# A change to a kernel

A Trainium2 kernel in raw Bass. Each change is traced through the code before it is run; then its result is given, and at the end why.

## The inputs

From the reference program:

~~~python
kernel_name = 'mk_gnn_preln_d4_gnn_r32_dc3f7c'
~~~

The reference program's inputs, by name, type and shape:

~~~text
x: float32 [50000, 96]
src: int32 [50000]
dst: int32 [50000]
edge_attr_32: float32 [50000, 32]
edge_attr_96: float32 [50000, 96]
edge_weight: float32 [50000]
L0_gnn_Wq: float32 [96, 96]
L0_gnn_bq: float32 [96]
L0_gnn_Wk: float32 [96, 96]
L0_gnn_bk: float32 [96]
L0_gnn_We: float32 [96, 96]
L0_gnn_be: float32 [96]
L0_gnn_Wv: float32 [96, 96]
L0_gnn_bv: float32 [96]
L1_gnn_mW1: float32 [128, 96]
L1_gnn_mb1: float32 [96]
L1_gnn_mW2: float32 [96, 96]
L1_gnn_mb2: float32 [96]
L1_gnn_gW1: float32 [128, 96]
L1_gnn_gb1: float32 [96]
L1_gnn_gW2: float32 [96, 1]
L1_gnn_gb2: float32 [1]
L1_gnn_uW1: float32 [192, 96]
L1_gnn_ub1: float32 [96]
L1_gnn_uW2: float32 [96, 96]
L1_gnn_ub2: float32 [96]
L1_gnn_ln_g: float32 [96]
L1_gnn_ln_b: float32 [96]
L3_gnn_W: float32 [96, 96]
L3_gnn_b: float32 [96]
~~~

## The kernel

This version passes the check below. Parts that the changes do not touch are left out, as marked.

~~~python
from contextlib import ExitStack
import concourse.bass as bass
from concourse import mybir
P = 128
N = 50000
D = 96
HEADS = 8
HD = D // HEADS
ED = 32
CH = -(-N // (P * 8)) * 8
J = 8
NB = CH // J
PAIRS = NB // 2
PER = [PAIRS + 1, PAIRS]
K = 4
HALF = J // 2
OF = [len(range(h, NB, K)) for h in range(K)]
GB = K
ROWS = P * CH
# ... lines 20 to 22 left out
CHS = CH + J
SLOTS = P * CHS
YW = 2 * D + 5
NX = NB + 1
# ... lines 27 to 31 left out
WZ = D + HEADS
# ... lines 33 to 43 left out
    def __init__(self, eng, sem, per_step=0):
        self.eng, self.sem, self.per_step = eng, sem, per_step
        self.first, self.base, self.n = 0, 0, 0
    def loop(self):
        self.first, self.n = self.n, 0
    def step(self, index):
        self.base, self.n = index * self.per_step + self.first, 0
    def add(self, ins):
        ins.then_inc(self.sem, 1)
        self.n += 1
    def settle(self):
        self.eng.wait_ge(self.sem, self.base + self.n)
    def do(self, ins):
        self.add(ins)
        self.settle()
    def end(self):
        assert self.n == self.per_step, (self.n, self.per_step)
# ... lines 61 to 65 left out
    def wait(self, eng, h, count):
        eng.wait_ge(self.pair[h], count + self.base[h])
# ... lines 68 to 70 left out
def after(eng, sem, count):
    if isinstance(count, int) and count < 1:
        return
    eng.wait_ge(sem, count)
# ... lines 75 to 81 left out
    first = 1 - (-max(lags)) // K
    last = (total - 1 + min(min(lags), 0)) // K
# ... lines 84 to 109 left out
def program(nc, x, src, dst, edge_attr_32, edge_attr_96, edge_weight,
            Wq, bq, Wk, bk, We, be, Wv, bv,
            mW1, mb1, mW2, mb2, gW1, gb1, gW2, gb2, uW1, ub1, uW2, ub2, ln_g, ln_b, W3, b3, out):
    V, A, T, G = nc.vector, nc.scalar, nc.tensor, nc.gpsimd
# ... lines 114 to 128 left out
    x3s_t = dram("x3s_t", SLOTS, D)
    y_t = [dram(f"y{k}_t", ROWS + SLOTS, D) for k in range(2)]
    c_t = dram("c_t", SLOTS, D)
    z_t = dram("z_t", ROWS + SLOTS, D)
# ... lines 133 to 136 left out
    with outer:
        def sb(name, shape, dt=F32, ctx=outer):
            return ctx.enter_context(nc.sbuf_tensor(name, shape, dt))
        def ps(name, shape, ctx):
            return ctx.enter_context(nc.psum_tensor(name, shape, F32))
        s_stream = [Stream([nc.alloc_semaphore(name=f"gathered{k}_{h}") for h in range(K)]) for k in range(3)]
# ... lines 143 to 157 left out
        def quad(name):
            return [sem(f"{name}_{h}") for h in range(K)]
        def cols(t, b):
            return t[:, bass.ds(b * J, J)]
        def rows_of(table, first, b):
            return table[first:first + ROWS, :].rearrange("(p j) d -> p j d", p=P)[:, bass.ds(b * J, J), :]
        def slots_of(table, first, b):
            return table[first:first + SLOTS, :].rearrange("(p j) d -> p j d", p=P)[:, bass.ds(b * J, J), :]
# ... lines 166 to 169 left out
        def edges_only(run):
            return lambda b, n, h: None if isinstance(b, int) and b == NB else run(b, n, h)
# ... lines 172 to 183 left out
        ident = sb("ident", [P, P])
        B = sb("B", [P, P])
# ... lines 186 to 189 left out
        kc_e = sb("kc_e", [P, CHS, 5])
        zx = sb("zx", [P, YW])
# ... lines 192 to 196 left out
        scan_s = sb("scan_s", [P, K, J, 3])
        idx_s = sb("idx_s", [P, K, J], I32)
        F = sb("F", [P, WZ])
        Z = sb("Z", [P, WZ])
        s_turn_v, s_turn_p, s_turn_s = (nc.alloc_semaphore(name=f"{e}_turns") for e in ("vector", "pool", "sync"))
# ... lines 202 to 215 left out
        r_all = sb("r_all", [P, 3, D])
# ... lines 217 to 237 left out
        def tiles(b, w):
            return 1 if isinstance(b, int) and b == NB else w
        def half(g, run):
            return edges_only(run) if g else run
        def ln_stats(dve, own, b, xin, st, mv, s_mv, w=J):
# ... lines 243 to 259 left out
        def ln_norm(act, b, xin, to, rn, s_rn, func, w=J):
# ... lines 261 to 273 left out
        def scan_step(dve, own, h, w, g, S, slots=2, s_s=None, done=None):
# ... lines 275 to 287 left out
        with ExitStack() as ph:
# ... lines 289 to 318 left out
            s_iota, s_zero, s_v, s_diag, s_pf = (sem("iotas"), sem("zeros_set"), sem("graph_vector"),
# ... lines 320 to 451 left out
        with ExitStack() as p0:
# ... lines 453 to 462 left out
            s_x, s_g, s_st, s_sh, s_sx = (quad("n0_x_in"), s_stream[0], quad("n0_stored"), quad("n0_h_stored"),
                                          quad("n0_own_stored"))
            s_ix, s_mv, s_sd, s_rn, s_h, s_tp, s_tc, s_kf, s_kd, s_one = map(sem, (
                "n0_rows_set", "n0_stats", "n0_root", "n0_scale", "n0_h_ready", "n0_tp_full", "n0_tp_copied",
                "n0_kv_full", "n0_kv_copied", "n0_ones"))
            s_own1, s_own2, s_kz, s_wf, s_wc = map(sem, (
                "n0_vector_stats", "n0_vector_scale", "n0_pointers_zeroed", "n0_weights_full", "n0_weights_copied"))
            with nc.Block() as block:
                @block.sync
                def _(sp):
                    def load(b, n, h):
                        after(sp, s_h, b - 3)
                        load_padded(sp, xs[:, h, 0], x, x_tail, b, s_x[h])
# ... lines 476 to 501 left out
                    def step(b, n, h):
                        after(pool, s_ix, b + 1)
                        after(pool, s_h, b - 3)
                        pool.wait_ge(s_sx[h], 16 * n)
                        gathers(x, lambda j: xs[:, h, 1, j, :], h, s_g[h])
                        if isinstance(b, int) and b == 0:
                            G.memset(hT[D:D + 1], 1.0).then_inc(s_one, 1)
# ... lines 509 to 534 left out
                def _(act):
                    def slots(b, n, h):
# ... lines 537 to 543 left out
                    def norm(b, n, h):
# ... lines 545 to 547 left out
                        for s in range(2):
                            for j in range(J):
                                c = slice(s * J + j, s * J + j + 1)
                                last = A.activation(hh[:, h, s, j, :], xs[:, h, s, j, :], ACT.Relu,
                                                    scale=rn[:, h, 0, c], bias=rn[:, h, 1, c])
# ... lines 553 to 562 left out
                def _(dve):
# ... lines 564 to 580 left out
                    def scale(b, n, h):
# ... lines 582 to 592 left out
        with ExitStack() as p0:
# ... lines 594 to 611 left out
            pu = [ps(f"d1_pu{g}", [P, 4 * P], p0) for g in range(2)]
# ... lines 613 to 616 left out
            s_te, s_tc, s_eo, s_ee, s_pu, s_ut, s_po, s_hs = map(sems, (
                "d1_te_full", "d1_te_copied", "d1_eo_full", "d1_e_ready", "d1_pu_full", "d1_gelu",
                "d1_po_full", "d1_h_ready"))
            s_sl, s_one, s_mv, s_sd, s_rn, s_ln, s_x2, s_mv2, s_sd2, s_rn2, s_y0 = map(sem, (
                "d1_slots", "d1_ones", "d1_stats", "d1_root", "d1_scale", "d1_ln_ready", "d1_x2_ready", "d1_stats2",
                "d1_root2", "d1_scale2", "d1_y0_ready"))
            s_own1, s_own2, s_own3, s_own4, s_own5 = map(sem, (
                "d1_vector_stats", "d1_vector_scale", "d1_vector_x2", "d1_vector_stats2", "d1_vector_scale2"))
            with nc.Block() as block:
                @block.sync
                def _(sp):
                    def load(b, n, h):
                        after(sp, s_te[0], b - 3)
                        after(sp, s_te[1], b - 3)
                        load_padded(sp, ea[:, h], edge_attr_96, e96_tail, b, s_ea[h])
# ... lines 632 to 642 left out
                    def load_x(b, n, h):
                        after(sp, s_x2, b - 3)
                        load_padded(sp, xs[:, h], x, x_tail, b, s_x[h])
# ... lines 646 to 664 left out
                    def step(b, n, h):
                        after(pool, s_sl, 2 * b + 2)
                        pool.sem_inc(s_turn_p)
                        for j in range(J):
                            G.indirect_dma_start(
                                out=kv_t.rearrange("r (a w) -> (r a) w", w=WP),
                                out_offset=bass.IndirectOffsetOnAxis(ap=idx_s[:, h, j:j + 1], axis=0),
                                in_=seg_s[:, h, j, :], in_offset=None, bounds_check=bound, oob_is_err=False
                            ).then_inc(s_sc[h], 16)
# ... lines 674 to 715 left out
                def _(act):
                    def slots(b, n, h):
# ... lines 718 to 745 left out
                def _(dve):
# ... lines 747 to 756 left out
                    def add(g):
                        def run(b, n, h):
                            c = slice(4 * g, 4 * g + 4)
                            after(dve, s_ln, b - 3)
                            dve.wait_ge(s_h0[h], 16 * (n + 1))
                            after(dve, s_po[g], b + 1)
                            V.tensor_tensor(hs[:, h, c, :], h0[:, h, c, :], po[g][:], ALU.add).then_inc(s_hs[g], 1)
                        return run
# ... lines 765 to 770 left out
                    def scale(b, n, h):
# ... lines 772 to 796 left out
        with ExitStack() as p1:
# ... lines 798 to 802 left out
            g_ = sb("e0_g", [P, K, J, WZ], F32, p1)
            S = sb("e0_S", [P, K, J, WZ], F32, p1)
# ... lines 805 to 808 left out
            xb = sb("e0_xb", [P, 2, J, D], F32, p1)
# ... lines 810 to 822 left out
            pc = qb[0][:, 0:WZ]
            s_hd, s_e, s_x, s_g, s_ss, s_sh = (
                quad("e0_hd_in"), quad("e0_e_in"), quad("e0_x_in"), s_stream[0], quad("e0_sums_stored"),
                quad("e0_h_stored"))
            s_td, s_dc, s_qf, s_qk, s_tp, s_tc, s_uf, s_uc, s_sb, s_su = map(sems, (
                "e0_td_full", "e0_td_copied", "e0_q_full", "e0_q_by_k", "e0_tp_full", "e0_tp_copied", "e0_u_full",
                "e0_u_ready", "e0_xb_stored", "e0_u_stored"))
            s_ix, s_ms, s_pe, s_ke, s_rs, s_sc, s_ex, s_rd, s_s, s_rz, s_ho, s_x1, s_xb, s_mv, s_sd, s_rn, s_h = map(sem, (
# ... lines 831 to 833 left out
            s_own1, s_own2, s_own3, s_own4, s_v, s_cr, s_x0, s_one = map(sem, (
# ... lines 835 to 838 left out
            with nc.Block() as block:
                @block.sync
                def _(sp):
# ... lines 842 to 850 left out
                    def load_x(b, n, h):
                        after(sp, s_x1, b - 3)
                        if isinstance(b, int) and b == K:
                            sp.wait_ge(s_x0, 1)
                        sp.sem_inc(s_turn_s)
                        sp.dma_start(xs[:, h], rows_of(xd_t, 0, b)).then_inc(s_x[h], 16)
# ... lines 857 to 884 left out
                    def step(b, n, h):
                        after(pool, s_ix, b + 1)
                        after(pool, s_rd, b - 3)
                        after(pool, s_pe, b - 3)
                        gathers(kv_t, lambda j: gk[:, h, j, :], h, s_g[h])
# ... lines 890 to 941 left out
                def _(act):
                    def slots(b, n, h):
# ... lines 944 to 987 left out
                def _(dve):
# ... lines 989 to 1026 left out
                    def sums(b, n, h):
# ... lines 1028 to 1049 left out
                    def add(b, n, h):
                        dve.wait_ge(s_x[h], 16 * (n + 1))
                        after(dve, s_h, b - 3)
                        after(dve, s_xb, b - 3)
                        V.tensor_tensor(x1[:, h], ho[:], xs[:, h], ALU.add).then_inc(s_x1, 1)
# ... lines 1055 to 1079 left out
                    def bias(b, n, h):
                        after(dve, s_sb[h % 2], 16 * pairs_before(n, h))
                        w = tiles(b, J)
                        V.tensor_tensor(xb[:, h % 2, 0:w], x1[:, h, 0:w], r_all[:, 1:2, :].to_broadcast([P, w, D]), ALU.add
                                        ).then_inc(s_xb, 1)
                    def scale(b, n, h):
# ... lines 1086 to 1094 left out
        with ExitStack() as p3:
# ... lines 1096 to 1100 left out
            g_ = sb("e1_g", [P, K, J, D], F32, p3)
            S = sb("e1_S", [P, K, J, D], F32, p3)
# ... lines 1103 to 1106 left out
            xb = sb("e1_xb", [P, K, J, D], F32, p3)
# ... lines 1108 to 1120 left out
            pu = ps("e1_pu", [P, 4 * P], p3)
            pv = [ps(f"e1_pv{g}", [P, 4, D], p3) for g in range(2)]
            s_e, s_g, s_ss, s_u, s_h1, s_xb, s_st = (
# ... lines 1124 to 1127 left out
            s_ix, s_ms, s_s, s_tp, s_tc, s_pm, s_pg, s_mt, s_gt = map(sem, (
                "e1_rows_set", "e1_masks_set", "e1_sums", "e1_tp_full", "e1_tp_copied", "e1_pm_full", "e1_pg_full",
                "e1_m_gelu", "e1_g_gelu"))
            s_pr, s_ta, s_ut, s_mv, s_sd, s_rn, s_ln, s_x2, s_mv2, s_sd2, s_rn2, s_y0, s_yn = map(sem, (
                "e1_hidden", "e1_hidden_turned", "e1_hidden_gelu", "e1_stats", "e1_root", "e1_scale", "e1_ln_ready",
                "e1_x2_ready", "e1_stats2", "e1_root2", "e1_scale2", "e1_y0_by_vector", "e1_y0_by_scalar"))
            s_own, s_own2, s_own3, s_own4, s_own5, s_own6, s_one, s_cr, s_v = map(sem, (
                "e1_vector_scan", "e1_vector_stats", "e1_vector_scale", "e1_vector_x2",
                "e1_vector_stats2", "e1_vector_scale2", "e1_ones", "e1_carry", "e1_vector_first"))
            with nc.Block() as block:
                @block.sync
                def _(sp):
                    def load(b, n, h):
                        after(sp, s_tp, 2 * b - 6)
                        load_padded(sp, xe[:, h, :, 0:ED], edge_attr_32, e32_tail, b, s_e[h])
# ... lines 1143 to 1172 left out
                    def step(b, n, h):
                        after(pool, s_ix, b + 1)
                        after(pool, s_tp, 2 * b - 6)
                        gathers(h1_t, lambda j: xe[:, h, j, ED:ED + D], h, s_g[h])
# ... lines 1177 to 1251 left out
                def _(act):
                    def slots(b, n, h):
# ... lines 1254 to 1276 left out
                    def tanh(g):
                        def run(b, n, h):
                            after(act, s_pd[g], b - 3)
                            after(act, s_po[g], b + 1)
                            A.activation(gate[:, h, 4 * g:4 * g + 4, :], po[g][:, :, D:D + 1], ACT.Tanh,
                                         scale=0.5).then_inc(s_th[g], 1)
# ... lines 1283 to 1297 left out
                    def norm2(b, n, h):
                        act.wait_ge(s_st[h], 32 * n)
                        after(act, s_rn2, b + 1)
                        for j in range(tiles(b, HALF)):
                            last = A.activation(y0[:, h, j, :], x2[:, h, j, :], ACT.Relu,
                                                scale=rn2[:, h, 0, j:j + 1], bias=rn2[:, h, 1, j:j + 1])
# ... lines 1304 to 1309 left out
                def _(dve):
# ... lines 1311 to 1326 left out
                    def sums(b, n, h):
# ... lines 1328 to 1348 left out
                    def total(b, n, h):
                        (first_sums if isinstance(b, int) and b == NB else sums)(b, n, h)
                    def add(g):
                        def run(b, n, h):
                            w = tiles(b, 4)
                            c = slice(4 * g, 4 * g + w)
                            after(dve, s_ln, b - 3)
                            dve.wait_ge(s_h1[h], 16 * (n + 1))
                            after(dve, s_pv[g], b + 1)
                            V.tensor_tensor(hs[:, h, c, :], h1[:, h, c, :], pv[g][:, 0:w, :], ALU.add
                                            ).then_inc(s_hs[g], 1)
                        return half(g, run)
# ... lines 1361 to 1367 left out
                    def scale(b, n, h):
# ... lines 1369 to 1426 left out
        with ExitStack() as p5:
            g_ = sb("r0_g", [P, K, J, D], F32, p5)
            yo = sb("r0_yo", [P, K, J, D], F32, p5)
            S = sb("r0_S", [P, 2, J, D], F32, p5)
# ... lines 1431 to 1435 left out
            x3 = sb("d3_x3", [P, K, J, D], F32, p5)
# ... lines 1437 to 1440 left out
            ot = sb("d3_o", [P, K, J, D], F32, p5)
# ... lines 1442 to 1444 left out
            pu = [[ps(f"r0_pu{h}{g}", [P, 4, D], p5) for g in range(2)] for h in range(2)]
            tp = [ps(f"d3_tp{g}", [P, 4 * P], p5) for g in range(2)]
            po = [ps(f"d3_po{g}", [P, 4, D], p5) for g in range(2)]
            pc = pu[1][0][:, 0, :]
            s_g, s_yo, s_cx, s_st, s_xn, s_sz, s_so = (
                s_stream[0], quad("r0_own_in"), quad("r0_start_stored"), quad("r0_stored"), quad("d3_in"),
                quad("d3_z_stored"), quad("d3_out_stored"))
            s_ix, s_ms, s_ck, s_cy, s_cu, s_ss, s_up, s_y, s_own, s_v, s_cr, s_zv, s_zo = map(sem, (
                "r0_rows_set", "r0_masks_set", "r0_start_term", "r0_start_sum", "r0_start_added", "r0_sums", "r0_summed", "r0_values", "r0_vector",
                "r0_vector_first", "r0_carry", "r0_first_values", "r0_first_stored"))
            s_x3, s_xo, s_mv, s_sd, s_rn, s_h, s_tp, s_tc, s_pz, s_z, s_o, s_own1, s_own2 = map(sem, (
# ... lines 1456 to 1459 left out
            with nc.Block() as block:
                @block.sync
                def _(sp):
                    def load(b, n, h):
                        after(sp, s_x3, b - 3)
                        sp.sem_inc(s_turn_s)
                        sp.dma_start(xn[:, h], rows_of(x2n_t, 0, b)).then_inc(s_xn[h], 16)
                        sp.dma_start(yn[:, h], rows_of(y_t[0], 0, b)).then_inc(s_xn[h], 16)
# ... lines 1468 to 1491 left out
                    sp.dma_start(y_t[0][ROWS:ROWS + SLOTS, :].rearrange("(p j) d -> p j d", p=P)[:, CH + 1:CHS, :],
                                 zeros[:, 0:D].unsqueeze(1).to_broadcast([P, J - 1, D])).then_inc(s_zo, 16)
# ... lines 1494 to 1496 left out
                    sp.dma_start(first_slots(y_t[0], ROWS), zs[:]).then_inc(s_zo, 16)
                    sp.wait_ge(s_zo, 32)
                    for h in range(K):
# ... lines 1500 to 1502 left out
                        sp.wait_ge(s_so[h], 48 * OF[h])
# ... lines 1504 to 1507 left out
                    def step(b, n, h):
                        after(pool, s_ix, b + 1)
                        after(pool, s_ss, b - 3)
                        gathers(y_t[1], lambda j: g_[:, h, j, :], h, s_g[h])
                    skewed(pool, (0, step))
                @block.tensor
                def _(pe):
                    def start(b, n, h):
                        after(pe, s_cy, b + 1)
                        after(pe, s_y, b - 1)
                        for g in range(2):
                            last = T.matmul(pu[h % 2][g][:], ident[:], cy[:, h % 2, 4 * g:4 * g + 4, :],
                                            start=True, stop=False)
                        last.then_inc(s_cu, 1)
                    def add(b, n, h):
                        after(pe, s_ss, b + 1)
                        for g in range(2):
                            last = T.matmul(pu[h % 2][g][:], ident[:], S[:, h % 2, 4 * g:4 * g + 4, :], start=False, stop=True)
                        last.then_inc(s_up, 1)
                    def turn(b, n, h):
                        after(pe, s_h, b + 1)
                        for g in range(2):
# ... lines 1530 to 1532 left out
                            last.then_inc(s_tp, 1)
                    def product(b, n, h):
                        for g in range(2):
# ... lines 1536 to 1540 left out
                            last.then_inc(s_pz, 1)
                    skewed(pe, (-1, product), (-2, turn), (1, start), (1, add))
                    pe.wait_ge(s_y, NB - 1)
                    T.matmul(pc[:], B[:], S[:, (NB - 1) % 2, J - 1, :], start=True, stop=True).then_inc(s_cr, 1)
                @block.scalar
                def _(act):
                    def slots(b, n, h):
                        gather_rows(act, n, h, row_e, b, s_ix, s_g)
                        after(act, s_ss, b - 3)
                        A.copy(scan_s[:, h], cols(scan, b)).then_inc(s_ms, 1)
# ... lines 1551 to 1557 left out
                    def value(b, n, h):
                        act.wait_ge(s_st[h], 16 * n)
                        after(act, s_up, b + 1)
                        for j in range(J):
                            last = A.activation(ys[:, h, j, :], pu[h % 2][j // 4][:, j % 4, :], ACT.Copy,
                                                scale=cols(kc_e, b)[:, j, 0:1])
                        last.then_inc(s_y, 1)
                    def norm(b, n, h):
                        after(act, s_tp, 2 * b - 2)
                        ln_norm(act, b, x3[:, h], h3[:, h % 2], rn[:, h], s_rn, ACT.Relu).then_inc(s_h, 1)
                    def turned(b, n, h):
                        after(act, s_pz, 2 * b - 2)
                        for g in range(2):
                            after(act, s_tp, 2 * b + 1 + g)
                            A.copy(hT[:, h % 2, g, :], tp[g][0:D, :]).then_inc(s_tc, 1)
                    def copy(b, n, h):
                        act.wait_ge(s_sz[h], 16 * n)
                        after(act, s_o, b - 3)
                        for g in range(2):
                            after(act, s_pz, 2 * b + 1 + g)
                            A.copy(zt[:, h, 4 * g:4 * g + 4, :], po[g][:]).then_inc(s_z, 1)
# ... lines 1579 to 1584 left out
                def _(dve):
# ... lines 1586 to 1589 left out
                    def sums(b, n, h):
                        own.step(b)
                        after(dve, s_ms, b + 1)
                        after(dve, s_up, b - 1)
                        s_g.wait(dve, h, 16 * J * (n + 1))
                        scan_step(dve, own, h, D, g_[:, h], S, 2, s_ss, b + 1)
                        own.end()
                    def add(b, n, h):
                        dve.wait_ge(s_xn[h], 32 * (n + 1))
                        after(dve, s_h, b - 3)
                        after(dve, s_xo, b - 3)
                        V.tensor_tensor(x3[:, h], xn[:, h], yn[:, h], ALU.add).then_inc(s_x3, 1)
                        after(dve, s_x3, b + 1)
                        after(dve, s_rn, b - 3)
                        ln_stats(dve, own1, b, x3[:, h], st, mv[:, h], s_mv)
                    def scale(b, n, h):
# ... lines 1606 to 1608 left out
                    def bias(b, n, h):
                        after(dve, s_o, b - 3)
                        V.tensor_tensor(xo[:, h], x3[:, h], r_all[:, 2:3, :].to_broadcast([P, J, D]), ALU.add
                                        ).then_inc(s_xo, 1)
# ... lines 1613 to 1616 left out
                    def finish(b, n, h):
                        after(dve, s_xo, b + 1)
                        after(dve, s_z, 2 * b + 2)
                        dve.wait_ge(s_so[h], 48 * n)
                        V.tensor_tensor(ot[:, h], zt[:, h], xo[:, h], ALU.add).then_inc(s_o, 1)
# ... lines 1622 to 1626 left out
        with ExitStack() as p6:
            H = sb("H", [P, CH, D], F32, p6)
            g_ = sb("r_g", [P, GB, J, D], F32, p6)
            cs = sb("r_c", [P, K, J, D], F32, p6)
            S = sb("r_S", [P, 2, J, D], F32, p6)
            pu = [[ps(f"r_pu{h}{g}", [P, 4, D], p6) for g in range(2)] for h in range(2)]
            pc = ps("r_pc", [P, D], p6)
            p_end = ps("r_pe", [P, D], p6)
            s_v, s_ix, s_g, s_up, s_s, s_st, s_ss = (sem("r_vector"), sem("r_rows_set"), s_stream[2],
                                                     sem("r_summed"), sem("r_values"), sem("r_stored"), sem("r_sums"))
            s_c, s_h = quad("r_start_loaded"), quad("r_values_loaded")
            s_end = [sem(f"r_last_gathered_{k}") for k in range(2)]
            s_pu, s_pv = sem("r_last_parts_summed"), sem("r_last_parts_scaled")
            LB = NB - 1
            LEFT = 16 * len(s_end)
            s_cr, s_z, s_zo, s_fv = (sem("r_carry"), sem("r_first_values"), sem("r_first_stored"),
                                     sem("r_vector_first"))
# ... lines 1644 to 1667 left out
            with nc.Block() as block:
                @block.sync
                def _(sp):
                    def one(r, odd):
                        to = y_t[1 - odd]
                        def load(b, n, h):
                            if isinstance(r, int) and r == 0:
                                sp.dma_start(cols(H, b), slots_of(y_t[0], ROWS, b)).then_inc(s_h[h], 16)
                            after(sp, s_up, r * NB + b - 3)
                            sp.sem_inc(s_turn_s)
                            sp.dma_start(cs[:, h], slots_of(c_t, 0, b)).then_inc(s_c[h], 16)
                        def store(b, n, h):
                            if is_last(b):
                                after(sp, s_pv, r + 1)
                                sp.sem_inc(s_turn_s)
# ... lines 1683 to 1685 left out
                                sp.sem_inc(s_turn_s)
# ... lines 1687 to 1690 left out
                            sp.sem_inc(s_turn_s)
                            sp.dma_start(slots_of(to, ROWS, b), cols(H, b)).then_inc(s_st, 16)
                        after(sp, s_up, r * NB)
                        sp.sem_inc(s_turn_s)
                        skewed(sp, (1, store), (-3, load))
                        after(sp, s_z, r + 1)
                        sp.dma_start(first_slots(to, ROWS), zs[:]).then_inc(s_zo, 16)
# ... lines 1698 to 1702 left out
                def _(pool):
                    def one(r, odd):
                        after(pool, s_st, 16 * (NB + 1) * r)
                        after(pool, s_zo, 16 * r)
                        pool.sem_inc(s_turn_p)
                        def step(b, n, h):
# ... lines 1709 to 1713 left out
                            G.sem_inc(s_turn_p)
# ... lines 1715 to 1722 left out
                def _(pe):
                    def one(r, odd):
                        def start(b, n, h):
                            if isinstance(r, int) and r == 0:
                                pe.wait_ge(s_h[h], 16 * (n + 1))
                            pe.wait_ge(s_c[h], 16 * (r * OF[h] + n + 1))
                            after(pe, s_s, r * NB + b - 1)
                            parts = [(pu[h % 2][0][:], slice(0, 4)), (pu[h % 2][1][:], slice(4, 8))]
                            if is_last(b):
                                parts[1:] = [(pu[h % 2][1][:, 0:3, :], slice(4, 7)), (p_end[:], slice(7, 8))]
                            for to, c in parts:
                                T.matmul(to, ident[:], cols(H, b)[:, c, :], start=True, stop=False)
                                T.matmul(to, ident[:], cs[:, h, c, :], start=False, stop=False)
                        def add(b, n, h):
                            if is_last(b):
# ... lines 1738 to 1744 left out
                                T.matmul(pc[:], B[:], S[:, h % 2, J - 1, :], start=True, stop=True).then_inc(s_cr, 1)
                                T.matmul(p_end[:], ident[:], S[:, h % 2, J - 1, :], start=False, stop=True
                                         ).then_inc(s_up, 1)
# ... lines 1748 to 1752 left out
                            last.then_inc(s_up, 1)
# ... lines 1754 to 1757 left out
                def _(act):
                    def one(r, odd):
                        def slots(b, n, h):
                            s_g.wait(act, h, gathered(r, n, h))
                            A.copy(idx_s[:, h, :], cols(row_e, b)).then_inc(s_ix, 1)
                            after(act, s_ss, r * NB + b - 3)
                            A.copy(scan_s[:, h], cols(scan, b)).then_inc(s_ix, 1)
                        def value(b, n, h):
# ... lines 1766 to 1768 left out
                            for j in range(J):
# ... lines 1770 to 1776 left out
                                last = A.activation(v[:, j, :], pu[h % 2][j // 4][:, j % 4, :], ACT.Copy,
                                                    scale=k[:, j, 0:1])
                            last.then_inc(s_s, 1)
                        after(act, s_ss, r * NB)
                        skewed(act, (-2, slots), (1, value))
                    rounds(act, one)
                @block.vector
                def _(dve):
                    own, first = Own(dve, s_v), Own(dve, s_fv)
                    first.do(V.memset(S[:], 0.0))
                    def one(r, odd):
                        def step(b, n, h):
                            own.base, own.n = r * per_round + b * per_batch, 0
                            after(dve, s_ix, 2 * (r * NB + b) + 2)
                            after(dve, s_up, r * NB + b - 1)
                            ends = {J - 2: s_end[0], J - 1: s_end[1]} if is_last(b) else {}
                            s_g.wait(dve, h, gathered(r, n + 1, h, 16 * len(ends)))
                            for j in range(J):
                                if j in ends:
                                    dve.wait_ge(ends[j], 16 * (r + 1))
                                sums_of(own, h, j, g_[:, h % GB], S, None if j < J - 1 else s_ss)
                            dve.wait_ge(s_ss, r * NB + b + 1)
                            assert own.n == per_batch
                            dve.sem_inc(s_turn_v)
                        skewed(dve, (0, step))
                        own.base, own.n = r * per_round + NB * per_batch, 0
                        finish_round(dve, own, s_cr, r + 1, zs[:], s_z, pc)
                        assert own.n == 3
                        dve.wait_ge(s_z, r + 1)
                        dve.sem_inc(s_turn_v)
                    rounds(dve, one)
        s_g.close(OF, MID)
        s_g.base[LB % K] -= LEFT * MID
        hand_over()
        with ExitStack() as p7:
            g_ = sb("l_g", [P, K, J, D], F32, p7)
            yo = sb("l_yo", [P, K, J, D], F32, p7)
            cs = sb("l_c", [P, K, J, D], F32, p7)
            S = sb("l_S", [P, 2, J, D], F32, p7)
# ... lines 1816 to 1821 stand in the diff
            st = sb("l_st", [P, K, J, 6], F32, p7)
            mv = sb("l_mv", [P, K, J, 2], F32, p7)
            rn = sb("l_rn", [P, K, 3, J], F32, p7)
            rz = sb("l_root", [P, 1], F32, p7)
            pu = [[ps(f"l_pu{h}{g}", [P, 4, D], p7) for g in range(2)] for h in range(2)]
            tp = [ps(f"l_tp{g}", [P, 4 * P], p7) for g in range(2)]
            po = [ps(f"l_po{g}", [P, 4, D], p7) for g in range(2)]
            pc = pu[1][0][:, 0, :]
            s_g = s_stream[0]
            s_ld, s_x2, s_sx, s_sz = quad("l_loaded"), quad("l_x2_in"), quad("l_x3_stored"), quad("l_z_stored")
# ... lines 1832 to 1839 stand in the diff
                def _(sp):
                    def load(b, n, h):
                        after(sp, s_up, b - 3)
                        sp.dma_start(yo[:, h], slots_of(y_t[0], ROWS, b)).then_inc(s_ld[h], 16)
                        sp.dma_start(cs[:, h], slots_of(c_t, 0, b)).then_inc(s_ld[h], 16)
                    def load_x2(b, n, h):
# ... lines 1846 to 1853 stand in the diff
                    skewed(sp, (-1, edges_only(load)), (0, edges_only(load_x2)), (2, store_x3), (5, store_z), total=NX)
                    clear_stale(sp)
                    for h in range(K):
                        sp.wait_ge(s_sx[h], 16 * OFX[h])
                        sp.wait_ge(s_sz[h], 16 * OFX[h])
                @block.gpsimd
                def _(pool):
                    def step(b, n, h):
                        after(pool, s_ix, b + 1)
                        after(pool, s_ss, b - 3)
                        gathers(y_t[0], lambda j: g_[:, h, j, :], h, s_g[h])
                    skewed(pool, (0, step))
                @block.tensor
                def _(pe):
                    def start(b, n, h):
                        pe.wait_ge(s_ld[h], 32 * (n + 1))
                        after(pe, s_xv, b - 1)
                        for g in range(2):
                            c = slice(4 * g, 4 * g + 4)
                            T.matmul(pu[h % 2][g][:], ident[:], yo[:, h, c, :], start=True, stop=False)
                            T.matmul(pu[h % 2][g][:], ident[:], cs[:, h, c, :], start=False, stop=False)
                    def add(b, n, h):
                        after(pe, s_ss, b + 1)
                        for g in range(2):
                            last = T.matmul(pu[h % 2][g][:], ident[:], S[:, h % 2, 4 * g:4 * g + 4, :],
                                            start=False, stop=True)
                        last.then_inc(s_up, 1)
                        if isinstance(b, int) and b == NB - 1:
                            pe.wait_ge(s_xv, NB - 1)
                            T.matmul(pc, B[:], S[:, h % 2, J - 1, :], start=True, stop=True).then_inc(s_cr, 1)
                    def turn(b, n, h):
                        after(pe, s_h, b + 1)
                        for g in range(tiles(b, 2)):
                            after(pe, s_tc, 2 * b + g - 1)
                            for j in range(tiles(b, 4)):
                                last = T.transpose(tp[g][0:D, j * P:(j + 1) * P], h3[:, h % 2, 4 * g + j, :], ident[:])
                            last.then_inc(s_tp, 1)
                    def product(b, n, h):
                        for g in range(tiles(b, 2)):
# ... lines 1893 to 1897 left out
                            last.then_inc(s_pz, 1)
                    skewed(pe, (1, edges_only(add)), (0, edges_only(start)), (5, product), (4, turn), total=NX)
                @block.scalar
                def _(act):
                    def slots(b, n, h):
                        s_g.wait(act, h, 16 * J * n)
                        A.copy(idx_s[:, h, :], cols(row_e, b)).then_inc(s_ix, 1)
                        after(act, s_ss, b - 3)
                        A.copy(scan_s[:, h], cols(scan, b)).then_inc(s_ms, 1)
                    def value(b, n, h):
                        after(act, s_up, b + 1)
                        after(act, s_x3, b - 1)
                        for j in range(J):
                            last = A.activation(xv[:, h % 2, j, :], pu[h % 2][j // 4][:, j % 4, :], ACT.Copy,
                                                scale=cols(kc_e, b)[:, j, 4:5])
                        last.then_inc(s_xv, 1)
                    def norm(b, n, h):
                        after(act, s_tp, 2 * b - 2)
                        ln_norm(act, b, x3[:, h], h3[:, h % 2], rn[:, h], s_rn, ACT.Relu, tiles(b, J)).then_inc(s_h, 1)
                    def turned(b, n, h):
                        after(act, s_pz, 2 * b - 2)
                        for g in range(tiles(b, 2)):
                            after(act, s_tp, 2 * b + 1 + g)
                            c = slice(0, P * tiles(b, 4))
                            A.copy(hT[:, h % 2, g, c], tp[g][0:D, c]).then_inc(s_tc, 1)
                    def weigh(b, n, h):
                        act.wait_ge(s_sz[h], 16 * n)
                        for j in range(tiles(b, J)):
                            if j % 4 == 0:
                                after(act, s_pz, 2 * b + 1 + j // 4)
                            last = A.activation(zt[:, h, j, :], po[j // 4][:, j % 4, :], ACT.Copy,
                                                scale=cols(kc_e, b)[:, j, 3:4])
                        last.then_inc(s_z, 1)
                    skewed(act, (-2, edges_only(slots)), (1, edges_only(value)), (3, norm), (5, weigh), (4, turned),
                           (2, lambda b, n, h: ln_root(act, b, mv[:, h], rn[:, h], s_mv, s_sd)), total=NX)
                @block.vector
                def _(dve):
                    own, first = Own(dve, s_v, 2 * J - 1), Own(dve, s_fv)
                    own1, own2 = Own(dve, s_own1, 1), Own(dve, s_own2, 1)
                    first.add(V.memset(S[:], 0.0))
                    first.do(V.reciprocal(rz[:], zx[:, 2 * D:2 * D + 1]))
                    first.do(V.tensor_tensor(rz[:], rz[:], zx[:, 2 * D + 4:YW], ALU.mult))
                    def sums(b, n, h):
                        own.step(b)
                        after(dve, s_ms, b + 1)
                        after(dve, s_up, b - 1)
# ... lines 1944 to 1951 stand in the diff
                            dve.wait_ge(s_zv, 1)
                            V.scalar_tensor_tensor(out=x3[:, h, 0, :], in0=zs[:], scalar=rz[:], in1=zx[:, D:2 * D],
                                                   op0=ALU.mult, op1=ALU.add).then_inc(s_x3, 1)
                        else:
                            after(dve, s_xv, b + 1)
                            dve.wait_ge(s_x2[h], 16 * (n + 1))
                            V.tensor_tensor(x3[:, h], xv[:, h % 2], x2[:, h], ALU.add).then_inc(s_x3, 1)
                        after(dve, s_x3, b + 1)
                        after(dve, s_rn, b - 3)
                        ln_stats(dve, own1, b, x3[:, h], st[:, h], mv[:, h], s_mv, tiles(b, J))
                    def scale(b, n, h):
# ... lines 1963 to 1997 stand in the diff
                        after(pool, s_o, b + 1)
                        pool.sem_inc(s_turn_p)
                        for j in range(1 if isinstance(b, int) and b == NB else J):
                            G.indirect_dma_start(
                                out=out, out_offset=bass.IndirectOffsetOnAxis(ap=dst_s[:, h, j:j + 1], axis=0),
                                in_=ot[:, h, j, :], in_offset=None, bounds_check=bound, oob_is_err=False
                            ).then_inc(s_d[h], 16)
                    skewed(pool, (0, edges_only(step)), (2, scatter), total=NX)
                    for h in range(K):
# ... lines 2007 to 2057 stand in the diff
        'L0_gnn_Wq', 'L0_gnn_bq', 'L0_gnn_Wk', 'L0_gnn_bk', 'L0_gnn_We', 'L0_gnn_be', 'L0_gnn_Wv', 'L0_gnn_bv',
        'L1_gnn_mW1', 'L1_gnn_mb1', 'L1_gnn_mW2', 'L1_gnn_mb2', 'L1_gnn_gW1', 'L1_gnn_gb1', 'L1_gnn_gW2',
        'L1_gnn_gb2', 'L1_gnn_uW1', 'L1_gnn_ub1', 'L1_gnn_uW2', 'L1_gnn_ub2', 'L1_gnn_ln_g', 'L1_gnn_ln_b',
        'L3_gnn_W', 'L3_gnn_b']
def kernel(**inputs):
    import numpy as _np
    import concourse.bacc as _bacc
    from concourse import mybir as _mybir
    from concourse.bass_utils import run_bass_kernel_spmd as _run
    nc = _bacc.Bacc("TRN2", target_bir_lowering=False, num_devices=1)
    arrays, args = {}, []
    for name in _INS:
        a = _np.ascontiguousarray(inputs[name])
        arrays[f"in_{name}"] = a
        args.append(nc.dram_tensor(f"in_{name}", a.shape, _mybir.dt.from_np(a.dtype), kind="ExternalInput").ap())
    args.append(nc.dram_tensor("out_0", (N, D), F32, kind="ExternalOutput").ap())
    program(nc, *args)
    r = _run(nc, [arrays], core_ids=[0])
    return r.results[0]["out_0"]
~~~

## The check

Each version is built for the chip and then run in the instruction-level simulator with its race detector on. The run must end, and the outputs must be finite and agree with the reference within bounds. A version can fail by a data race, a semaphore race, a deadlock, NaN or inf, wrong values, a read of memory that it has not written, or a refusal by the build. The simulator fills memory that was never written with NaN and refuses most reads of bytes that still belong to an earlier tile. The race detector takes semaphore waits and drains, with what follows from them, as order. Queue order serves between TensorE's matmuls and transposes, except in the row-tile case below; on another engine it does not order a compute instruction's write after an earlier compute instruction's read, whatever the distance. It also counts as data races, when nothing orders them, two engines on one PSUM bank and 32-partition quadrant, reads included; two matmuls from different row tiles of one tiling mode into one bank and quadrant; and two Pool instructions in which different Q7 cores both read or both write the same 16 partitions, the cores being counted from each operand's start partition. A wait on an engine's compute instruction covers its earlier compute instructions. Most reads of SBUF or PSUM bytes last written under another tensor's name are refused, padding included.

## Change 1, to the kernel above

~~~diff
--- before.py
+++ after.py
@@ -1816,6 +1816,7 @@
             xv = sb("l_xv", [P, 2, J, D], F32, p7)
             x2 = sb("l_x2", [P, K, J, D], F32, p7)
             x3 = sb("l_x3", [P, K, J, D], F32, p7)
+            xb = sb("l_xb", [P, K, J, D], F32, p7)
             h3 = sb("l_h", [P, 2, J, D], F32, p7)
             hT = sb("l_hT", [D, 2, 2, 4 * P], F32, p7)
             zt = sb("l_z", [P, K, J, D], F32, p7)
@@ -1832,8 +1833,8 @@
             s_ix, s_ms, s_ss, s_up, s_xv, s_v, s_fv, s_cr, s_zv = map(sem, (
                 "l_rows_set", "l_masks_set", "l_sums", "l_summed", "l_values", "l_vector", "l_vector_first",
                 "l_carry", "l_first_values"))
-            s_x3, s_mv, s_sd, s_rn, s_h, s_tp, s_tc, s_pz, s_z, s_own1, s_own2 = map(sem, (
-                "l_x3", "l_stats", "l_root", "l_scale", "l_h_ready", "l_tp_full", "l_tp_copied", "l_po_full",
+            s_x3, s_xb, s_mv, s_sd, s_rn, s_h, s_tp, s_tc, s_pz, s_z, s_own1, s_own2 = map(sem, (
+                "l_x3", "l_x3_biased", "l_stats", "l_root", "l_scale", "l_h_ready", "l_tp_full", "l_tp_copied", "l_po_full",
                 "l_z_ready", "l_vector_stats", "l_vector_scale"))
             with nc.Block() as block:
                 @block.sync
@@ -1846,8 +1847,8 @@
                         after(sp, s_x3, b - 3)
                         sp.dma_start(x2[:, h], slots_of(x2s_t, 0, b)).then_inc(s_x2[h], 16)
                     def store_x3(b, n, h):
-                        after(sp, s_x3, b + 1)
-                        sp.dma_start(slots_of(x3s_t, 0, b), x3[:, h]).then_inc(s_sx[h], 16)
+                        after(sp, s_xb, b + 1)
+                        sp.dma_start(slots_of(x3s_t, 0, b), xb[:, h]).then_inc(s_sx[h], 16)
                     def store_z(b, n, h):
                         after(sp, s_z, b + 1)
                         sp.dma_start(slots_of(z_t, ROWS, b), zt[:, h]).then_inc(s_sz[h], 16)
@@ -1944,8 +1945,14 @@
                         s_g.wait(dve, h, 16 * J * (n + 1))
                         scan_step(dve, own, h, D, g_[:, h], S, 2, s_ss, b + 1)
                         own.end()
+                    def bias(b, n, h):
+                        dve.wait_ge(s_sx[h], 16 * n)
+                        after(dve, s_x3, b + 1)
+                        w = tiles(b, J)
+                        V.tensor_tensor(xb[:, h, 0:w], x3[:, h, 0:w], r_all[:, 2:3, :].to_broadcast([P, w, D]), ALU.add
+                                        ).then_inc(s_xb, 1)
                     def add(b, n, h):
-                        dve.wait_ge(s_sx[h], 16 * n)
+                        after(dve, s_xb, b - 3)
                         after(dve, s_h, b - 3)
                         if isinstance(b, int) and b == NB:
                             finish_round(dve, first, s_cr, 1, zs[:], s_zv, pc)
@@ -1963,35 +1970,42 @@
                         after(dve, s_h, b - 3)
                         own2.step(b)
                         ln_scale(dve, own2, b, mv[:, h], rn[:, h], s_sd, s_rn)
-                    skewed(dve, (0, edges_only(sums)), (3, scale), (2, add), total=NX)
+                    skewed(dve, (0, edges_only(sums)), (3, scale), (2, add), (2, bias), total=NX)
         s_g.close(OF)
         hand_over()
         with ExitStack() as p8:
             dst_s = sb("e3_out_s", [P, K, J], I32, p8)
             g_ = sb("e3_g", [P, K, J, D], F32, p8)
+            gw = sb("e3_gw", [P, 2, J, D], F32, p8)
             S = sb("e3_S", [P, 2, J, D], F32, p8)
             zo = sb("e3_z", [P, K, J, D], F32, p8)
             x3 = sb("e3_x", [P, K, J, D], F32, p8)
+            so = sb("e3_so", [P, 2, J, D], F32, p8)
             ot = sb("e3_o", [P, K, J, D], F32, p8)
+            pu = [[ps(f"e3_pu{h}{g}", [P, 4, D], p8) for g in range(2)] for h in range(2)]
             pc = ps("e3_pc", [P, D], p8)
-            s_g, s_d, s_ld = s_stream[0], s_stream[1], quad("e3_loaded")
-            s_ix, s_io, s_ms, s_o, s_own, s_v, s_cr = map(sem, (
-                "e3_rows_set", "e3_out_rows_set", "e3_masks_set", "e3_out_ready", "e3_vector", "e3_vector_first",
-                "e3_carry"))
+            s_g, s_d, s_ld, s_lx = s_stream[0], s_stream[1], quad("e3_z_loaded"), quad("e3_x_loaded")
+            s_ix, s_io, s_ms, s_gw, s_ss, s_up, s_so, s_o, s_own, s_v, s_cr = map(sem, (
+                "e3_rows_set", "e3_out_rows_set", "e3_masks_set", "e3_weighed", "e3_sums", "e3_summed", "e3_scaled",
+                "e3_out_ready", "e3_vector", "e3_vector_first", "e3_carry"))
             with nc.Block() as block:
                 @block.sync
                 def _(sp):
-                    def load(b, n, h):
+                    def load_z(b, n, h):
+                        after(sp, s_so, b - 3)
+                        sp.sem_inc(s_turn_s)
+                        sp.dma_start(zo[:, h], slots_of(z_t, ROWS, b)).then_inc(s_ld[h], 16)
+                    def load_x(b, n, h):
                         after(sp, s_o, b - 3)
-                        sp.dma_start(zo[:, h], slots_of(z_t, ROWS, b)).then_inc(s_ld[h], 16)
-                        sp.dma_start(x3[:, h], slots_of(x3s_t, 0, b)).then_inc(s_ld[h], 16)
-                    skewed(sp, (0, load), total=NX)
+                        sp.sem_inc(s_turn_s)
+                        sp.dma_start(x3[:, h], slots_of(x3s_t, 0, b)).then_inc(s_lx[h], 16)
+                    skewed(sp, (0, load_z), (1, load_x), total=NX)
                 @block.gpsimd
                 def _(pool):
                     bound = pool.to_reg(N - 1)
                     def step(b, n, h):
                         after(pool, s_ix, b + 1)
-                        after(pool, s_o, b - 3)
+                        after(pool, s_gw, b - 3)
                         gathers(z_t, lambda j: g_[:, h, j, :], h, s_g[h])
                     def scatter(b, n, h):
                         after(pool, s_io, b + 1)
@@ -2007,51 +2021,71 @@
                         s_d.wait(pool, h, 16 * J * OF[h] + (16 if h == NB % K else 0))
                 @block.tensor
                 def _(pe):
-                    pe.wait_ge(s_o, NB)
-                    T.matmul(pc[:], B[:], S[:, (NB - 1) % 2, J - 1, :], start=True, stop=True).then_inc(s_cr, 1)
+                    def start(b, n, h):
+                        pe.wait_ge(s_ld[h], 16 * (n + 1))
+                        after(pe, s_so, b - 1)
+                        for g in range(2):
+                            T.matmul(pu[h % 2][g][:], ident[:], zo[:, h, 4 * g:4 * g + 4, :], start=True, stop=False)
+                    def add(b, n, h):
+                        after(pe, s_ss, b + 1)
+                        for g in range(2):
+                            last = T.matmul(pu[h % 2][g][:], ident[:], S[:, h % 2, 4 * g:4 * g + 4, :],
+                                            start=False, stop=True)
+                        last.then_inc(s_up, 1)
+                        if isinstance(b, int) and b == NB - 1:
+                            T.matmul(pc[:], B[:], S[:, h % 2, J - 1, :], start=True, stop=True).then_inc(s_cr, 1)
+                    skewed(pe, (1, add), (0, start))
                 @block.scalar
                 def _(act):
                     def slots(b, n, h):
                         s_g.wait(act, h, 16 * J * n)
                         A.copy(idx_s[:, h, :], cols(row_e, b)).then_inc(s_ix, 1)
-                        after(act, s_o, b - 3)
+                        after(act, s_ss, b - 3)
                         A.copy(scan_s[:, h], cols(scan, b)).then_inc(s_ms, 1)
                     def out_slots(b, n, h):
                         s_d.wait(act, h, 16 * J * n)
                         A.copy(dst_s[:, h, :], cols(out_e, b)).then_inc(s_io, 1)
-                    skewed(act, (-2, edges_only(slots)), (1, out_slots), total=NX)
+                    def weigh(b, n, h):
+                        s_g.wait(act, h, 16 * J * (n + 1))
+                        after(act, s_ss, b - 1)
+                        for j in range(J):
+                            last = A.activation(gw[:, h % 2, j, :], g_[:, h, j, :], ACT.Copy, scale=scan_s[:, h, j, 2:3])
+                        last.then_inc(s_gw, 1)
+                    def degree(b, n, h):
+                        after(act, s_up, b + 1)
+                        after(act, s_o, b - 1)
+                        for j in range(J):
+                            last = A.activation(so[:, h % 2, j, :], pu[h % 2][j // 4][:, j % 4, :], ACT.Copy,
+                                                scale=cols(kc_e, b)[:, j, 3:4])
+                        last.then_inc(s_so, 1)
+                    skewed(act, (-2, edges_only(slots)), (1, edges_only(weigh)), (2, edges_only(degree)), (1, out_slots),
+                           total=NX)
                 @block.vector
                 def _(dve):
-                    own, first = Own(dve, s_own, 2 * J + 4), Own(dve, s_v)
+                    own, first = Own(dve, s_own, 2 * J - 1), Own(dve, s_v)
                     first.add(V.memset(S[:], 0.0))
                     first.do(V.memset(F[:], 0.0))
+                    def sums(b, n, h):
+                        own.step(b)
+                        after(dve, s_ms, b + 1)
+                        after(dve, s_up, b - 1)
+                        after(dve, s_gw, b + 1)
+                        scan_step(dve, own, h, D, gw[:, h % 2], S, 2, s_ss, b + 1)
+                        own.end()
                     def finish(b, n, h):
-                        end = isinstance(b, int) and b == NB
-                        own.step(b)
-                        if end:
+                        s_d.wait(dve, h, 16 * J * n)
+                        dve.wait_ge(s_lx[h], 16 * (n + 1))
+                        if isinstance(b, int) and b == NB:
                             dve.wait_ge(s_cr, 1)
-                            s_d.wait(dve, h, 16 * J * n)
-                            dve.wait_ge(s_ld[h], 32 * (n + 1))
+                            dve.wait_ge(s_ld[h], 16 * (n + 1))
                             first.do(V.tensor_tensor(Z[:, 0:D], F[:, 0:D], pc[:], ALU.add))
-                            own.do(V.tensor_tensor(ot[:, h, 0, :], Z[:, 0:D], zo[:, h, 0, :], ALU.add))
-                            c, w = slice(0, 1), 1
-                        else:
-                            after(dve, s_ms, b + 1)
-                            s_g.wait(dve, h, 16 * J * (n + 1))
-                            own.do(V.tensor_tensor(g_[:, h], g_[:, h], scan_s[:, h, :, 2:3].to_broadcast([P, J, D]),
-                                                   ALU.mult))
-                            scan_step(dve, own, h, D, g_[:, h], S)
-                            s_d.wait(dve, h, 16 * J * n)
-                            dve.wait_ge(s_ld[h], 32 * (n + 1))
-                            own.do(V.tensor_tensor(ot[:, h], S[:, h % 2], zo[:, h], ALU.add))
-                            c, w = slice(0, J), J
-                        v = ot[:, h, c, :]
-                        own.do(V.tensor_tensor(v, v, cols(kc_e, b)[:, c, 3:4].to_broadcast([P, w, D]), ALU.mult))
-                        own.do(V.tensor_tensor(v, v, x3[:, h, c, :], ALU.add))
-                        V.tensor_tensor(v, v, r_all[:, 2:3, :].to_broadcast([P, w, D]), ALU.add).then_inc(s_o, 1)
-                        if not end:
-                            own.end()
-                    skewed(dve, (1, finish), total=NX)
+                            first.do(V.tensor_tensor(Z[:, 0:D], Z[:, 0:D], zo[:, h, 0, :], ALU.add))
+                            V.scalar_tensor_tensor(out=ot[:, h, 0, :], in0=Z[:, 0:D], scalar=zx[:, 2 * D + 3:2 * D + 4],
+                                                   in1=x3[:, h, 0, :], op0=ALU.mult, op1=ALU.add).then_inc(s_o, 1)
+                            return
+                        after(dve, s_so, b + 1)
+                        V.tensor_tensor(ot[:, h], so[:, h % 2], x3[:, h], ALU.add).then_inc(s_o, 1)
+                    skewed(dve, (1, edges_only(sums)), (2, finish), total=NX)
         s_g.close(OF)
         s_d.close(OFX)
 _INS = ['x', 'src', 'dst', 'edge_attr_32', 'edge_attr_96', 'edge_weight',
~~~

### Trace

1. The hunks in order.
 - p7 buffers: `xb` ("l_xb", [P,4,8,96]) added.
 - p7 semaphores: `s_xb` added.
 - `store_x3` waits on `s_xb` and stores `xb`.
 - DVE in p7: new `bias` writes `xb` from `x3` and `r_all[:,2:3]`. `add` swaps its `s_sx` wait for `s_xb` at b-3. `skewed` gains (2, bias).
 - p8 buffers: `gw`, `so`, four PSUM tensors `pu`. Semaphores: `s_lx`, `s_gw`, `s_ss`, `s_up`, `s_so`.
 - SP in p8: one load becomes `load_z` and `load_x`.
 - Pool: `g_` is released by `s_gw`.
 - PE: `start` and `add` are new, and `pc` moves into `add`.
 - ACT: `weigh` and `degree` are new. `slots` waits on `s_ss`.
 - DVE: `sums` and `finish` are split, and the tail uses `zx[:, 2D+3]`.

2. Sizes. CH = 49*8 = 392, NB = 49, NX = 50. Batch 49 is the tail, with h = 1 and n = 12. In p7 the seven four-slot buffers take 7*12288 = 86016 B, S, xv and h3 take 18432 B, hT takes 8192 B, and the rest is near 1.5 KB. That is about 114 KB, under p6, where H alone is 150528 B. p8 has four of 12288 B and three of 6144 B. In PSUM, p8 has four 1536-byte tensors plus `pc`, against eight bank-sized uses in p7. Space closes.

3. p7, x3 reuse. `add(b)` overwrites `x3[:,h]`. The earlier readers are `norm(b-4)` on ACT, covered by `after(dve, s_h, b - 3)`, and `ln_stats(b-4)` and `bias(b-4)` on DVE. `bias(b-4)` follows `ln_stats(b-4)` in the queue, so `after(dve, s_xb, b - 3)` covers both. SP no longer reads `x3`, so dropping the `s_sx` wait there is sound.

4. p7, xb. `bias(b)` waits `s_sx[h]` for 16*n, so the store of b-4 has landed. It also waits `s_x3` for b+1, which covers its read of `x3`. For b=0 the first wait is for 0. At b=49, w = 1 and only `xb[:,1,0]` is written, while the store takes all of `xb[:,1]`. Could columns 1 to 7 be unwritten? `bias(45)` wrote them under the same name. They go to padding slots as finite values, and p8 uses only column 0 of that batch.

5. p7 progress. SP runs `store_x3(t-2)` at tick t, and DVE runs `bias(t-2)` at tick t, after `add(t-2)`. That needs `load_x2(t-2)` from two ticks earlier. `bias` needs the store of t-6, long since issued. No cycle. The final SP waits on `s_sx` for 16*OFX cover the DRAM bytes before p8.

6. p8 loads. `load_z(b)` waits `s_so` for b-3, which is `degree(b-4)`. That waited `s_up`, hence the matmul of `start(b-4)` that read `zo[:,h]`. At b=49 this is `degree(45)`. `load_x(b)` waits for `finish(b-4)`, the only reader of `x3`. Each slot has its own semaphore with one DMA in flight, so 16*(n+1) is met by one set of increments only. The tail waits both `s_lx[1]` and `s_ld[1]` for 16*13 = 208.

7. PE. Tick t runs `add(t-1)`, then `start(t)`. `start(0)` opens `pu[0]`. In tick 1 `add(0)` closes it, then `start(1)` opens `pu[1]`. `start(2)` waits `s_so` for 1, so `degree(0)` has read `pu[0]`. At b=48, `start` waits 47, which is `degree(46)`. No two groups share a bank if each tensor has its own, and p7 has the same four shapes. ACT reads `pu[h%2]` only after `s_up` reaches b+1. Operands are legal: a 384-column fp32 output fits one bank.

8. S. `sums(b)` waits `s_up` for b-1, so `add(b-2)` has read that half. `add(b)` waits `s_ss` for b+1. The `pc` matmul runs once at b=48, reads the same half after the wait, and nothing rewrites S. The tail reads `pc` after `s_cr`. The `Own` count was 2J+4 with four extra operations. They leave, and the last scan step counts on `s_ss`, giving 2J-1, as in p7.

9. gw, g_, so. `weigh(b)` waits for 16*J*(n+1) gathers and for `s_ss` to reach b-1, so `sums(b-2)` is done with `gw[b%2]`. `sums(b)` waits `s_gw` for b+1. Gathers for b+4 wait for `weigh(b)`. `degree(b)` waits for `finish(b-2)` through `s_o` at b-1, and `finish(b)` waits `s_so` for b+1. `ot[:,h]` is guarded by `s_d`. All closed.

10. scan_s is now read by ACT itself. `slots(b)` writes `scan_s[:,h]` and increments `s_ms`, while `weigh(b)` has no `s_ms` wait. Is the write complete? For b>=2, `s_ss` at b-1 means `sums(b-2)`, which waited for `weigh(b-2)`. That ran at ACT tick b-1, after `slots(b)` at tick b-2, so the write is covered. For b=1, tick 2 first runs `slots(4)`, which waits `s_ss` for 1. That implies `weigh(0)` done, which covers `slots(1)`.

11. b=0 remains. `weigh(0)` at tick 1 waits only for gathers(0), and those need `s_ix` at 1, set by the index copy before the scan copy. No semaphore chain covers `scan_s[:,0]`. Between the write and the read stand the two copies each of slots 1, 2 and 3: six ACT instructions, plus the gather wait. The Trainium skill's VectorE page measures stale reads for consecutive instructions, ScalarE accumulator-to-scale included, and says one intervening DVE op removes it. It gives no count for ScalarE, though its queue is strict FIFO. The check denies queue order for a write after an earlier read, and this is a read after a distant write. This stays a residual risk, not a certain fault.

12. The opposite direction on `scan_s`: `slots(b+4)` rewrites the slot after `s_ss` reaches b+1. That implies `weigh(b)` and `sums(b)` done. Closed by the semaphore.

13. Progress in p8 at tick t. `sums(t-1)` needs `weigh(t-1)`, which needs `s_ss` at t-2, met two ticks earlier. `degree(t-2)` needs `add(t-2)`, PE tick t-1. `finish(t-2)` needs that degree and scatter(t-6). `start(t)` needs degree(t-2). `slots(t+2)` needs gathers(t-2) and `sums(t-2)`. `scatter(t-2)` needs `finish(t-2)`. No cycle.

14. Values. The old result was (S+z)*kc3 + x3 + r. The new one is kc3*(z+S) from PSUM plus the stored x3+r. In the tail, Z = F+pc+z is scaled by `zx[:, 2D+3]` plus x3. p7 uses `zx` columns 2D and 2D+4 as kc columns 0 and 4 of the tail slot, so 2D+3 matches column 3. The lines filling `zx` are left out. `first.do` settles each `Z` write before its read.

15. Weighing. Buffer reuse, counts and values close. The riskiest access is the `scan_s` read in `weigh`. From b=1 it is closed by the `s_ss` chain, and at b=0 only by queue order over six instructions. A race there is the leading alternative, and a pass is more likely.

Verdict before the run: it passes the check (chance of passing: 70 in 100).

### Result

The version failed with a data race.

~~~text
RaceCondition: Single-core race (core 0)
READ(scan_s) without proper synchronization with prior op WRITE(scan_s) which is Activation instruction #14181, but this READ is only synchronized with Activation instructions through #14180.
Prior Instruction I-33475 : ACT TensorCopy out=[dt.float32@scan_s_set:[[96, 128], [1, 24]]] in=[dt.float32@scan_set:[[1176, 128], [1, 24]]]  update:S[e3_masks_set]++1
Current Instruction I-33486 : ACT Activation wait:S[gathered0_0]>=10112 out=[dt.float32@e3_gw_set:[[1536, 128], [1, 96]]] in=[dt.float32@e3_g_set:[[3072, 128], [1, 96]], 0, dt.float32@scan_s_set+2:[[96, 128], [1, 1]], 0] func=ActivationFunctionType.Copy 
~~~

## Trying a fix

Step 11 found this. The refused read is `weigh(0)`'s `scale=scan_s[:, h, j, 2:3]`; its wait `gathered0_0` >= 10112 reaches ACT only through #14180, the index copy, while #14181 (I-33475) writes `scan_s` and raises `e3_masks_set`. `weigh` needs that semaphore, `s_ms`, at `b + 1`.

~~~diff
--- before.py
+++ after.py
@@ -2048,4 +2048,5 @@
                     def weigh(b, n, h):
                         s_g.wait(act, h, 16 * J * (n + 1))
+                        after(act, s_ms, b + 1)
                         after(act, s_ss, b - 1)
                         for j in range(J):
~~~

`slots(b)` raises `s_ms` to `b + 1` when its `scan_s` copy completes, three ACT ticks before `weigh(b)`, so the wait orders every batch's read and cannot deadlock. No count, buffer or space total changes. The remaining risk is a second fault hidden behind this early stop, in the PSUM sums, the tail or the left-out helpers; the printed waits for `gw`, `so`, `pu` and `xb` all close, so a pass is likely. Chance of passing: 88 in 100.

The patched version passed the check.

The run confirms that the fault is gone and that no second one follows it, though the patched version was not run on a chip. The patch cures the fault and gives up no part of the change: ACT waits on its own earlier mask copy. From batch 1 on the `s_ss` chain already gave that order, so there the wait adds none.

## Why change 1 failed

The rule is the check's own: semaphore waits and drains give order, and among compute instructions queue order serves only between TensorE's matmuls and transposes, except in the row-tile case. It therefore also refuses a read after a write on ACT that no wait or drain covers, whatever the distance. Before the change ACT did not read `scan_s` in this phase (p8); the vector engine did, behind `after(dve, s_ms, b + 1)`.

Harm on a chip is unsettled: six ACT copies and a gather lie between. The Trainium skill's VectorE page measures stale dependent reads between consecutive instructions of one engine with no semaphore, and reports that one intervening DVE op removes them.

The trace in hindsight. Step 11 found the exact pair and went wrong in its close: "The check denies queue order for a write after an earlier read, and this is a read after a distant write. This stays a residual risk". It assumed that distance counts as order for a read after a write. The check lists semaphore waits and drains as order and grants queue order to TensorE's matmuls and transposes, except in the row-tile case; nothing there lets six intervening ACT instructions stand in for a wait. Step 15 then weighed the race as less likely than a pass, although the wait is missing on every schedule. Step 10's chains for b=1 and b>=2 recount correctly, as does the space in step 2. The patched version passed with the wait added in `weigh` alone, so no second fault lay behind this one.

To carry over. When work moves to an engine other than TensorE that itself wrote one of the operands, check that some wait or drain covers that write, in the first batches too, where the lagged waits are skipped. A gather that waits on the instruction just before the write does not cover it.
